# Moving the run boundaries in the group schedule of a three-layer CIN tower: more of the next block's layer 0 put at the end of the earlier run, with matching loads, evacuation lags and transpose positions

A Trainium2 kernel in raw Bass, reviewed for correctness before it was run.

## The reference

~~~python
import numpy as np
import jax
import jax.numpy as jnp
def _softmax(x, axis=-1):
    return jax.nn.softmax(x, axis=axis)
def _gelu(x):
    return jax.nn.gelu(x, approximate=True)
def _silu(x):
    return jax.nn.silu(x)
def _sigmoid(x):
    return jax.nn.sigmoid(x)
def _layernorm(x, axis=-1, eps=1e-05):
    m = jnp.mean(x, axis=axis, keepdims=True)
    v = jnp.var(x, axis=axis, keepdims=True)
    return (x - m) / jnp.sqrt(v + eps)
def _scatter_add(tgt, idx, src, axis=0):
    return tgt.at[idx].add(src)
def _segment_sum(src, seg, n):
    return jax.ops.segment_sum(src, seg, n)
kernel_name = 'mk_dlrm_tower_d1_rec_r8_dd8236'
def setup_inputs(seed: int=0):
    np.random.seed(seed)
    _w = jnp.asarray
    def _rec_inputs():
        import jax
        import jax.numpy as jnp
        _tk = jax.random.key(seed)
        dense_ctx = jax.random.normal(jax.random.fold_in(_tk, 190), (512, 16), jnp.float32)
        ids = jnp.stack([jax.random.randint(jax.random.fold_in(_tk, 200 + f), (512,), 0, v, jnp.int32) for f, v in enumerate([1250, 1000, 1250, 1000, 12500, 1000, 1250, 1250, 1000, 125000, 1250, 125000, 1250, 1000, 1000, 125000, 12500, 125000, 1000, 12500, 125000, 125000, 125000, 12500, 1250, 125000, 1250, 12500, 125000, 125000, 1250, 12500, 12500, 1250, 1250, 1000, 1250, 1250, 12500])], axis=1)
        tbl_0 = 0.05 * jax.random.normal(jax.random.fold_in(_tk, 500 + 0), (1250, 16), jnp.float32)
        tbl_1 = 0.05 * jax.random.normal(jax.random.fold_in(_tk, 500 + 1), (1000, 16), jnp.float32)
        tbl_2 = 0.05 * jax.random.normal(jax.random.fold_in(_tk, 500 + 2), (1250, 16), jnp.float32)
        tbl_3 = 0.05 * jax.random.normal(jax.random.fold_in(_tk, 500 + 3), (1000, 16), jnp.float32)
        tbl_4 = 0.05 * jax.random.normal(jax.random.fold_in(_tk, 500 + 4), (12500, 16), jnp.float32)
        tbl_5 = 0.05 * jax.random.normal(jax.random.fold_in(_tk, 500 + 5), (1000, 16), jnp.float32)
        tbl_6 = 0.05 * jax.random.normal(jax.random.fold_in(_tk, 500 + 6), (1250, 16), jnp.float32)
        tbl_7 = 0.05 * jax.random.normal(jax.random.fold_in(_tk, 500 + 7), (1250, 16), jnp.float32)
        tbl_8 = 0.05 * jax.random.normal(jax.random.fold_in(_tk, 500 + 8), (1000, 16), jnp.float32)
        tbl_9 = 0.05 * jax.random.normal(jax.random.fold_in(_tk, 500 + 9), (125000, 16), jnp.float32)
        tbl_10 = 0.05 * jax.random.normal(jax.random.fold_in(_tk, 500 + 10), (1250, 16), jnp.float32)
        tbl_11 = 0.05 * jax.random.normal(jax.random.fold_in(_tk, 500 + 11), (125000, 16), jnp.float32)
        tbl_12 = 0.05 * jax.random.normal(jax.random.fold_in(_tk, 500 + 12), (1250, 16), jnp.float32)
        tbl_13 = 0.05 * jax.random.normal(jax.random.fold_in(_tk, 500 + 13), (1000, 16), jnp.float32)
        tbl_14 = 0.05 * jax.random.normal(jax.random.fold_in(_tk, 500 + 14), (1000, 16), jnp.float32)
        tbl_15 = 0.05 * jax.random.normal(jax.random.fold_in(_tk, 500 + 15), (125000, 16), jnp.float32)
        tbl_16 = 0.05 * jax.random.normal(jax.random.fold_in(_tk, 500 + 16), (12500, 16), jnp.float32)
        tbl_17 = 0.05 * jax.random.normal(jax.random.fold_in(_tk, 500 + 17), (125000, 16), jnp.float32)
        tbl_18 = 0.05 * jax.random.normal(jax.random.fold_in(_tk, 500 + 18), (1000, 16), jnp.float32)
        tbl_19 = 0.05 * jax.random.normal(jax.random.fold_in(_tk, 500 + 19), (12500, 16), jnp.float32)
        tbl_20 = 0.05 * jax.random.normal(jax.random.fold_in(_tk, 500 + 20), (125000, 16), jnp.float32)
        tbl_21 = 0.05 * jax.random.normal(jax.random.fold_in(_tk, 500 + 21), (125000, 16), jnp.float32)
        tbl_22 = 0.05 * jax.random.normal(jax.random.fold_in(_tk, 500 + 22), (125000, 16), jnp.float32)
        tbl_23 = 0.05 * jax.random.normal(jax.random.fold_in(_tk, 500 + 23), (12500, 16), jnp.float32)
        tbl_24 = 0.05 * jax.random.normal(jax.random.fold_in(_tk, 500 + 24), (1250, 16), jnp.float32)
        tbl_25 = 0.05 * jax.random.normal(jax.random.fold_in(_tk, 500 + 25), (125000, 16), jnp.float32)
        tbl_26 = 0.05 * jax.random.normal(jax.random.fold_in(_tk, 500 + 26), (1250, 16), jnp.float32)
        tbl_27 = 0.05 * jax.random.normal(jax.random.fold_in(_tk, 500 + 27), (12500, 16), jnp.float32)
        tbl_28 = 0.05 * jax.random.normal(jax.random.fold_in(_tk, 500 + 28), (125000, 16), jnp.float32)
        tbl_29 = 0.05 * jax.random.normal(jax.random.fold_in(_tk, 500 + 29), (125000, 16), jnp.float32)
        tbl_30 = 0.05 * jax.random.normal(jax.random.fold_in(_tk, 500 + 30), (1250, 16), jnp.float32)
        tbl_31 = 0.05 * jax.random.normal(jax.random.fold_in(_tk, 500 + 31), (12500, 16), jnp.float32)
        tbl_32 = 0.05 * jax.random.normal(jax.random.fold_in(_tk, 500 + 32), (12500, 16), jnp.float32)
        tbl_33 = 0.05 * jax.random.normal(jax.random.fold_in(_tk, 500 + 33), (1250, 16), jnp.float32)
        tbl_34 = 0.05 * jax.random.normal(jax.random.fold_in(_tk, 500 + 34), (1250, 16), jnp.float32)
        tbl_35 = 0.05 * jax.random.normal(jax.random.fold_in(_tk, 500 + 35), (1000, 16), jnp.float32)
        tbl_36 = 0.05 * jax.random.normal(jax.random.fold_in(_tk, 500 + 36), (1250, 16), jnp.float32)
        tbl_37 = 0.05 * jax.random.normal(jax.random.fold_in(_tk, 500 + 37), (1250, 16), jnp.float32)
        tbl_38 = 0.05 * jax.random.normal(jax.random.fold_in(_tk, 500 + 38), (12500, 16), jnp.float32)
        _rk = jax.random.fold_in(_tk, 7)
        W_top1 = 0.0606339 * jax.random.normal(jax.random.fold_in(_tk, 801), (272, 512), jnp.float32)
        W_top2 = 0.0441942 * jax.random.normal(jax.random.fold_in(_tk, 802), (512, 256), jnp.float32)
        W_top3 = 0.0625 * jax.random.normal(jax.random.fold_in(_tk, 803), (256, 1), jnp.float32)
        b_top1 = jnp.zeros((512,), jnp.float32)
        b_top2 = jnp.zeros((256,), jnp.float32)
        return (dense_ctx, ids, tbl_0, tbl_1, tbl_2, tbl_3, tbl_4, tbl_5, tbl_6, tbl_7, tbl_8, tbl_9, tbl_10, tbl_11, tbl_12, tbl_13, tbl_14, tbl_15, tbl_16, tbl_17, tbl_18, tbl_19, tbl_20, tbl_21, tbl_22, tbl_23, tbl_24, tbl_25, tbl_26, tbl_27, tbl_28, tbl_29, tbl_30, tbl_31, tbl_32, tbl_33, tbl_34, tbl_35, tbl_36, tbl_37, tbl_38, W_top1, b_top1, W_top2, b_top2, W_top3)
    dense_ctx, ids, tbl_0, tbl_1, tbl_2, tbl_3, tbl_4, tbl_5, tbl_6, tbl_7, tbl_8, tbl_9, tbl_10, tbl_11, tbl_12, tbl_13, tbl_14, tbl_15, tbl_16, tbl_17, tbl_18, tbl_19, tbl_20, tbl_21, tbl_22, tbl_23, tbl_24, tbl_25, tbl_26, tbl_27, tbl_28, tbl_29, tbl_30, tbl_31, tbl_32, tbl_33, tbl_34, tbl_35, tbl_36, tbl_37, tbl_38, W_top1, b_top1, W_top2, b_top2, W_top3 = _rec_inputs()
    def _L0_rec_setup():
        import jax, jax.numpy as jnp
        import numpy as np
        B, F0, D = (256, 39, 16)
        LAYER_SIZES = [128, 128, 128]
        key = jax.random.key(seed)
        ks = jax.random.split(key, 1 + 2 * len(LAYER_SIZES))
        inputs = jax.random.normal(ks[0], (B, F0, D), dtype=jnp.float32)
        out = {'inputs': inputs}
        field_nums = [F0]
        for i, size in enumerate(LAYER_SIZES):
            fk = field_nums[-1]
            fan_in = F0 * fk
            scale = np.sqrt(2.0 / (fan_in + size)).astype(np.float32)
            out[f'w{i}'] = jax.random.normal(ks[1 + 2 * i], (F0, fk, size), dtype=jnp.float32) * scale
            out[f'b{i}'] = jnp.zeros((size,), dtype=jnp.float32)
            field_nums.append(size // 2)
        return out
    _L0_rec_all = _L0_rec_setup()
    _L0_rec_in = {k: v for k, v in _L0_rec_all.items() if k in ('w0', 'w1', 'w2', 'b0', 'b1', 'b2')}
    del _L0_rec_all
    return {'dense_ctx': dense_ctx, 'ids': ids, 'tbl_0': tbl_0, 'tbl_1': tbl_1, 'tbl_2': tbl_2, 'tbl_3': tbl_3, 'tbl_4': tbl_4, 'tbl_5': tbl_5, 'tbl_6': tbl_6, 'tbl_7': tbl_7, 'tbl_8': tbl_8, 'tbl_9': tbl_9, 'tbl_10': tbl_10, 'tbl_11': tbl_11, 'tbl_12': tbl_12, 'tbl_13': tbl_13, 'tbl_14': tbl_14, 'tbl_15': tbl_15, 'tbl_16': tbl_16, 'tbl_17': tbl_17, 'tbl_18': tbl_18, 'tbl_19': tbl_19, 'tbl_20': tbl_20, 'tbl_21': tbl_21, 'tbl_22': tbl_22, 'tbl_23': tbl_23, 'tbl_24': tbl_24, 'tbl_25': tbl_25, 'tbl_26': tbl_26, 'tbl_27': tbl_27, 'tbl_28': tbl_28, 'tbl_29': tbl_29, 'tbl_30': tbl_30, 'tbl_31': tbl_31, 'tbl_32': tbl_32, 'tbl_33': tbl_33, 'tbl_34': tbl_34, 'tbl_35': tbl_35, 'tbl_36': tbl_36, 'tbl_37': tbl_37, 'tbl_38': tbl_38, 'W_top1': W_top1, 'b_top1': b_top1, 'W_top2': W_top2, 'b_top2': b_top2, 'W_top3': W_top3, 'L0_rec_w0': _L0_rec_in['w0'], 'L0_rec_w1': _L0_rec_in['w1'], 'L0_rec_w2': _L0_rec_in['w2'], 'L0_rec_b0': _L0_rec_in['b0'], 'L0_rec_b1': _L0_rec_in['b1'], 'L0_rec_b2': _L0_rec_in['b2']}
def reference(dense_ctx, ids, tbl_0, tbl_1, tbl_2, tbl_3, tbl_4, tbl_5, tbl_6, tbl_7, tbl_8, tbl_9, tbl_10, tbl_11, tbl_12, tbl_13, tbl_14, tbl_15, tbl_16, tbl_17, tbl_18, tbl_19, tbl_20, tbl_21, tbl_22, tbl_23, tbl_24, tbl_25, tbl_26, tbl_27, tbl_28, tbl_29, tbl_30, tbl_31, tbl_32, tbl_33, tbl_34, tbl_35, tbl_36, tbl_37, tbl_38, W_top1, b_top1, W_top2, b_top2, W_top3, L0_rec_w0, L0_rec_w1, L0_rec_w2, L0_rec_b0, L0_rec_b1, L0_rec_b2):
    import jax
    import jax.numpy as jnp
    def _L0_rec_ref(inputs, w0, w1, w2, b0, b1, b2):
        import jax, jax.numpy as jnp
        import numpy as np
        B, F0, D = (256, 39, 16)
        LAYER_SIZES = [128, 128, 128]
        x0 = inputs
        xk = inputs
        params = [(w0, b0), (w1, b1), (w2, b2)]
        n_layers = len(params)
        direct = []
        for idx, (W, b) in enumerate(params):
            z = jnp.einsum('bhd,bkd,hks->bsd', x0, xk, W) + b[None, :, None]
            z = jax.nn.relu(z)
            if idx != n_layers - 1:
                half = z.shape[1] // 2
                xk = z[:, :half, :]
                direct.append(z[:, half:, :])
            else:
                direct.append(z)
        logit = jnp.sum(jnp.concatenate(direct, axis=1), axis=-1)
        return logit
    e = jnp.stack([tbl_0[ids[:, 0]], tbl_1[ids[:, 1]], tbl_2[ids[:, 2]], tbl_3[ids[:, 3]], tbl_4[ids[:, 4]], tbl_5[ids[:, 5]], tbl_6[ids[:, 6]], tbl_7[ids[:, 7]], tbl_8[ids[:, 8]], tbl_9[ids[:, 9]], tbl_10[ids[:, 10]], tbl_11[ids[:, 11]], tbl_12[ids[:, 12]], tbl_13[ids[:, 13]], tbl_14[ids[:, 14]], tbl_15[ids[:, 15]], tbl_16[ids[:, 16]], tbl_17[ids[:, 17]], tbl_18[ids[:, 18]], tbl_19[ids[:, 19]], tbl_20[ids[:, 20]], tbl_21[ids[:, 21]], tbl_22[ids[:, 22]], tbl_23[ids[:, 23]], tbl_24[ids[:, 24]], tbl_25[ids[:, 25]], tbl_26[ids[:, 26]], tbl_27[ids[:, 27]], tbl_28[ids[:, 28]], tbl_29[ids[:, 29]], tbl_30[ids[:, 30]], tbl_31[ids[:, 31]], tbl_32[ids[:, 32]], tbl_33[ids[:, 33]], tbl_34[ids[:, 34]], tbl_35[ids[:, 35]], tbl_36[ids[:, 36]], tbl_37[ids[:, 37]], tbl_38[ids[:, 38]]], axis=1)
    z = _L0_rec_ref(e, L0_rec_w0, L0_rec_w1, L0_rec_w2, L0_rec_b0, L0_rec_b1, L0_rec_b2)
    z = z.reshape(z.shape[0], -1)
    h = jnp.concatenate([z, dense_ctx], axis=1)
    h = jnp.maximum(h @ W_top1 + b_top1, 0.0)
    h = jnp.maximum(h @ W_top2 + b_top2, 0.0)
    y = h @ W_top3
    return y
_drawn_inputs = setup_inputs
def setup_inputs(seed=0):
    import zlib
    import numpy as np
    out = dict(_drawn_inputs(seed))
    spreads = {'b_top1': (0.0, 2.0),
     'b_top2': (0.0, 2.0),
     'L0_rec_b0': (0.0, 0.343),
     'L0_rec_b1': (0.0, 0.5),
     'L0_rec_b2': (0.0, 0.8)}
    factors = {'tbl_0': 8.0,
     'tbl_1': 8.0,
     'tbl_2': 8.0,
     'tbl_3': 8.0,
     'tbl_4': 8.0,
     'tbl_5': 8.0,
     'tbl_6': 8.0,
     'tbl_7': 8.0,
     'tbl_8': 8.0,
     'tbl_9': 8.0,
     'tbl_10': 8.0,
     'tbl_11': 8.0,
     'tbl_12': 8.0,
     'tbl_13': 8.0,
     'tbl_14': 8.0,
     'tbl_15': 8.0,
     'tbl_16': 8.0,
     'tbl_17': 8.0,
     'tbl_18': 8.0,
     'tbl_19': 8.0,
     'tbl_20': 8.0,
     'tbl_21': 8.0,
     'tbl_22': 8.0,
     'tbl_23': 8.0,
     'tbl_24': 8.0,
     'tbl_25': 8.0,
     'tbl_26': 8.0,
     'tbl_27': 8.0,
     'tbl_28': 8.0,
     'tbl_29': 8.0,
     'tbl_30': 8.0,
     'tbl_31': 8.0,
     'tbl_32': 8.0,
     'tbl_33': 8.0,
     'tbl_34': 8.0,
     'tbl_35': 8.0,
     'tbl_36': 8.0,
     'tbl_37': 8.0,
     'tbl_38': 8.0,
     'L0_rec_w0': 8.0,
     'L0_rec_w1': 6.084,
     'L0_rec_w2': 4.807,
     'dense_ctx': 8.0}
    for name, (base, spread) in spreads.items():
        noise = np.random.default_rng([zlib.crc32(name.encode()), seed]).standard_normal(out[name].shape)
        drawn = base * np.exp(spread * noise) if base else spread * noise
        out[name] = jnp.asarray(drawn.astype(out[name].dtype))
    for name, factor in factors.items():
        out[name] = (out[name] * factor).astype(out[name].dtype)
    return out
~~~

## The kernel before

This version passed the check below.

~~~python
from contextlib import ExitStack
import concourse.bass as bass
from concourse import mybir
F32 = mybir.dt.float32
F32R = mybir.dt.float32r
I32 = mybir.dt.int32
ALU = mybir.AluOpType
ACT = mybir.ActivationFunctionType
AX_X = mybir.AxisListType.X
P = 128
SPLIT = {0: ((4, 5),), 1: ((4, 5), (10, 11), (14, 15)), 2: ((4, 5), (10, 11), (14, 15))}
P_RING, B_RING = 8, 4
MID = 4
class Group:
    def __init__(self, layer, tiles, block):
        self.layer, self.tiles, self.block, self.slot = layer, tiles, block, None
def cin_tower(nc, dense_ctx, ids, tables, W_top1, b_top1, W_top2, b_top2, W_top3, cin_w, cin_b, out):
    B, DENSE = dense_ctx.shape
    F = len(tables)
    D = tables[0].shape[1]
    S_OUT = cin_w[0].shape[2]
    MAPS = cin_w[1].shape[1]
    H1, H2 = W_top1.shape[1], W_top2.shape[1]
    BT = B // P
    BB = P // 2
    NB = B // BB
    COLS = BB * D
    BANK = 512
    CH = COLS // BANK
    SHIFTS = F // 2 + 1
    SH_PER = P // F
    TILES = {0: -(-SHIFTS // SH_PER), 1: -(-F * MAPS // P), 2: -(-F * MAPS // P)}
    ROWS = {0: [F * SH_PER] * TILES[0]}
    ROWS[1] = ROWS[2] = [min(P, F * MAPS - P * t) for t in range(TILES[1])]
    assert B % P == 0 and MAPS == 64 and S_OUT == P and F % 2 == 1 and D == 16
    STACK = TILES[1] - 1
    pairs = [(t, t + 1) for t in range(0, STACK - 1, 2)]
    GROUPS = {0: [tuple(range(t, min(t + 2, TILES[0]))) for t in range(0, TILES[0], 2)]}
    GROUPS[1] = GROUPS[2] = pairs[:MID] + [(STACK - 1, STACK)] + pairs[MID:]
    assert ROWS[1][STACK] == MAPS and STACK % 2 == 1
    def kind(l, t):
        if l and t == STACK:
            return "stack"
        return "split" if any(t in g for g in SPLIT[l]) else "whole"
    def is_split(g):
        return kind(g.layer, g.tiles[0]) == "split"
    def is_cut(g):
        return any(kind(g.layer, t) != "whole" for t in g.tiles)
    def layer(l, block):
        return [Group(l, g, block) for g in GROUPS[l]]
    def half(b):
        zero, two = layer(0, b + 1)[1:], layer(2, b)
        return zero[:2] + two[:2] + zero[2:] + two[2:] + with_next(b + 1)
    def with_next(b):
        one = layer(1, b)
        return one[:-1] + layer(0, b + 1)[:1] + one[-1:]
    def n_tiles(groups):
        return sum(len(g.tiles) for g in groups)
    def n_cuts(groups):
        return sum(map(is_cut, groups))
    prologue = layer(0, 0) + with_next(0)
    body = half(0) + half(1)
    tail = [g for g in half(0) if (g.layer, g.block) != (0, 2)] + layer(2, 1)
    HALF = len(half(0))
    assert 2 * HALF % P_RING == 0 and P_RING % 2 == 0
    for groups, ahead in ((prologue, len(body) - len(prologue)), (body, 0), (tail, 0)):
        for n, g in enumerate(groups):
            g.slot = 2 * (n + ahead) % P_RING
    class Run:
        def __init__(self, groups, body_no=None):
            self.groups, self.prologue, self.body_no = groups, body_no is None, body_no
            self.g0 = self.t0 = self.c0 = self.b0 = 0
            if body_no is not None:
                self.g0 = len(prologue) + body_no * len(body)
                self.t0 = n_tiles(prologue) + body_no * n_tiles(body)
                self.c0 = n_cuts(prologue) + body_no * n_cuts(body)
                self.b0 = body_no * 2
        def find(self, l, block):
            return [n for n, g in enumerate(self.groups) if (g.layer, g.block) == (l, block)]
        def block(self, n):
            return self.b0 + self.groups[n].block
        def products(self, n):
            return self.g0 + n + 1
        def tiles(self, n, k=0):
            if n < 0:
                return self.t0 - n_tiles(body[len(body) + n + 1:]) - (len(body[n].tiles) - 1 - k)
            return self.t0 + n_tiles(self.groups[:n]) + k + 1
        def cuts(self, n):
            return self.c0 + (n_cuts(self.groups[:n + 1]) if n >= 0 else -n_cuts(body[len(body) + n + 1:]))
        def back(self, n, fits):
            for m in range(n - 1, -1 if self.prologue else -len(pairs) - 1, -1):
                g = self.groups[m] if m >= 0 else body[m]
                for k in reversed(range(len(g.tiles))):
                    if fits(g, k):
                        return m, k
            return None
        def same(self, m):
            return self.groups[m] if m >= 0 else body[m]
    w_at, n_of = {}, {"whole": 0, "split": 0, "stack": 0}
    for l in range(3):
        for t in range(TILES[l]):
            w_at[l, t] = n_of[kind(l, t)]
            n_of[kind(l, t)] += 1
    def tiles_of(what):
        return [(l, t) for l in range(3) for t in range(TILES[l]) if kind(l, t) == what]
    with ExitStack() as ctx:
        def sb(name, shape, dt=F32):
            return ctx.enter_context(nc.sbuf_tensor(name, shape, dt))
        def psum(name, shape):
            return ctx.enter_context(nc.psum_tensor(name, shape, F32))
        def sem(name):
            return ctx.enter_context(nc.semaphore(name))
        x0rep = sb("x0rep", [P, TILES[1], COLS])
        staged = x0rep[:].rearrange("p t c -> p (t c)")
        w_whole = sb("w_whole", [P, n_of["whole"], S_OUT])
        w_high = sb("w_high", [P, n_of["split"], S_OUT], F32R)
        w_low = sb("w_low", [P, n_of["split"], S_OUT], F32R)
        w_stack = sb("w_stack", [P, n_of["stack"], S_OUT], F32R)
        w_stack_low = sb("w_stack_low", [MAPS, n_of["stack"], S_OUT], F32R)
        prod = sb("prod", [P, P_RING, COLS])
        high = sb("high", [P, 2, COLS], F32R)
        low = sb("low", [P, 2, COLS], F32R)
        stack = low[:, 0, :]
        xk = {1: sb("xk1", [P, COLS]), 2: sb("xk2", [P, COLS])}
        x0a = sb("x0a", [P, COLS])
        x0b = sb("x0b", [P, B_RING, COLS])
        direct01 = sb("direct01", [P, COLS])
        emb = sb("emb", [P, F, D])
        turned = sb("turned", [P, 2 * D * BB])
        x0t = turned[0:F, :].rearrange("p (i d b) -> p i d b", i=2, d=D)
        dense_t = turned[MAPS:MAPS + DENSE, 0:B]
        wt_dense = turned[MAPS:MAPS + DENSE, B:B + H1]
        ids_sb = sb("ids_sb", [P, BT, F], I32)
        ident = sb("ident", [P, P])
        sums = sb("sums", [P, 2, B])
        dense_sb = sb("dense_sb", [P, BT, DENSE])
        wt3 = sb("wt3", [P, H2 // P])
        bias = sb("bias", [P, 3 + H1 // P + H2 // P])
        MAIN = B - BB
        y_sb = emb[0:1].rearrange("p f d -> p (f d)")[:, 0:B]
        wt2 = x0a[:].rearrange("p (c m) -> p c m", m=H2)
        mlp = x0b[:].rearrange("p r c -> p (r c)")
        h1 = mlp[:, 0:H1 // P * MAIN].rearrange("p (m n) -> p m n", n=MAIN)
        h2 = mlp[:, H1 // P * MAIN:(H1 + H2) // P * MAIN].rearrange("p (m n) -> p m n", n=MAIN)
        wt1 = mlp[:, B_RING * COLS - 2 * H1:].rearrange("p (c m) -> p c m", m=H1)
        assert H1 // P * H2 == COLS and (H1 + H2) // P * MAIN + 2 * H1 <= B_RING * COLS
        z = [psum(f"z{l}", [P, COLS]) for l in range(3)]
        spare = [psum(f"spare{i}", [P, BANK]) for i in range(2)]
        w0_cols = nc.dram_tensor("w0_cols", (F, 2 * F, S_OUT), F32, kind="Internal").ap()
        w0_rows = nc.dram_tensor("w0_rows", (2 * F, F, S_OUT), F32, kind="Internal").ap()
        x0_dram = nc.dram_tensor("x0_dram", (NB, 2 * F, COLS), F32, kind="Internal").ap()
        s_ids = sem("ids_loaded")
        s_dense = sem("dense_loaded")
        s_wdram = sem("w0_copied")
        s_wraw = sem("cin_weights_loaded")
        s_zero = sem("staging_zeroed")
        s_mlpw = sem("mlp_weights_loaded")
        s_bias = sem("biases_loaded")
        s_ident = sem("identity_made")
        s_wsum = sem("pair_weights_added")
        s_wcopy = sem("whole_weights_copied")
        s_whigh = sem("high_weights_made")
        s_wlow = sem("low_weights_made")
        s_gather = sem("rows_gathered")
        s_turned = sem("transposes_done")
        s_x0t = sem("x0t_copied")
        s_dram = sem("x0_written")
        s_x0a = sem("x0a_loaded")
        s_x0b = [sem(f"x0b{i}_loaded") for i in range(B_RING)]
        s_x0rep = [sem(f"x0rep{t}_loaded") for t in range(TILES[1])]
        s_prod = sem("products_done")
        s_high = sem("highs_done")
        s_low = sem("lows_done")
        s_tile = sem("tiles_contracted")
        s_xk = {1: sem("xk1_ready"), 2: sem("xk2_ready")}
        s_read = [sem(f"z{l}_evacuated") for l in range(3)]
        s_sum01 = sem("direct01_summed")
        s_sum2 = sem("direct2_summed")
        s_dense_turned = sem("dense_transposed")
        s_dense_copied = sem("dense_copied")
        s_mlp_mm = sem("mlp_matmuls_done")
        s_mlp_act = sem("mlp_activated")
        s_out = sem("out_written")
        def block_rows(b):
            if isinstance(b, int):
                return x0_dram[b]
            return x0_dram[bass.ds(b, 1), :, :].rearrange("o r c -> (o r) c")
        RAW = {1: 0, 2: TILES[1] * S_OUT, 0: 2 * TILES[1] * S_OUT}
        RAW_T = RAW[0] + TILES[0] * S_OUT
        def raw(l, t, rows):
            return staged[0:rows, RAW[l] + t * S_OUT:RAW[l] + (t + 1) * S_OUT]
        N_WHOLE, N_HIGH, N_LOW = n_of["whole"], n_of["split"] + 2 * n_of["stack"], n_of["split"] + n_of["stack"]
        blk = ctx.enter_context(nc.Block())
        @blk.sync
        def _(sp):
            sp.dma_start(ids_sb[:], ids.rearrange("(t p) f -> p t f", p=P)).then_inc(s_ids, 16)
            sp.dma_start(dense_sb[:], dense_ctx.rearrange("(t p) f -> p t f", p=P)).then_inc(s_dense, 16)
            full = F * MAPS // P
            for l in (1, 2):
                flat = cin_w[l].rearrange("h k s -> (h k) s")
                dst = staged[:, RAW[l]:RAW[l] + full * S_OUT].rearrange("p (t s) -> p t s", s=S_OUT)
                sp.dma_start(dst, flat[0:full * P, :].rearrange("(t p) s -> p t s", p=P)).then_inc(s_wraw, 16)
                sp.dma_start(raw(l, full, F * MAPS - full * P), flat[full * P:, :]).then_inc(s_wraw, 16)
            def overlapped(b, row, step):
                rows = block_rows(b)[row:row + F, :]
                return bass.AP(rows.tensor, rows.offset, [[COLS, F], [step * COLS, SH_PER], [1, COLS]])
            def load_x0a(b):
                sp.dma_start(x0a[0:F * SH_PER, :], overlapped(b, F, 0)).then_inc(s_x0a, 16)
            def load_x0b(b, t):
                sp.dma_start(x0b[0:F * SH_PER, t % B_RING, :], overlapped(b, SH_PER * t, 1)
                             ).then_inc(s_x0b[t % B_RING], 16)
            def load_x0rep(b, t):
                for j in range(ROWS[1][t] // MAPS):
                    h = 2 * t + j or F
                    row = block_rows(b)[h:h + 1, :]
                    sp.dma_start(x0rep[j * MAPS:(j + 1) * MAPS, t, :],
                                 row.broadcast_to((MAPS, COLS))).then_inc(s_x0rep[t], 16)
            def heads(b):
                load_x0a(b)
                for t in range(B_RING):
                    load_x0b(b, t)
            def third(b, run, block):
                sp.wait_ge(s_prod, run.products(run.find(0, block)[0]))
                for t in range(B_RING, B_RING + 2):
                    load_x0b(b, t)
            def write_x0(bt, rounds):
                sp.wait_ge(s_x0t, rounds)
                for i in range(2):
                    for twice in (1, 0):
                        sp.dma_start(block_rows(bt * 2 + i)[twice * F:(twice + 1) * F, :],
                                     x0t[:, i].rearrange("p d b -> p (d b)")).then_inc(s_dram, 16)
            write_x0(0, D // 4)
            sp.wait_ge(s_dram, 4 * 16)
            heads(0)
            sp.wait_ge(s_wcopy, N_WHOLE)
            sp.wait_ge(s_whigh, N_HIGH)
            sp.wait_ge(s_wlow, N_LOW)
            for g in GROUPS[1]:
                for t in g:
                    load_x0rep(0, t)
                if g[0] + B_RING < TILES[0]:
                    sp.wait_ge(s_prod, g[0] // 2 + 1)
                    for t in range(g[0] + B_RING, min(g[0] + B_RING + 2, TILES[0])):
                        load_x0b(0, t)
            sp.wait_ge(s_prod, len(GROUPS[0]))
            heads(1)
            third(1, Run(prologue), 1)
            def one_half(run, i, turned):
                b = run.b0 + i
                sp.wait_ge(s_prod, run.products(run.find(0, i + 1)[0 if i == 0 else 1]))
                load_x0b(b + 1, B_RING + 2)
                for n, g in zip(run.find(2, i), GROUPS[2]):
                    sp.wait_ge(s_prod, run.products(n))
                    for t in g:
                        load_x0rep(b + 1, t)
                if turned is not None:
                    write_x0(turned, (turned + 1) * (D // 4))
                    sp.wait_ge(s_dram, (turned + 1) * 64)
            with nc.Fori(0, BT - 1, engines=[mybir.EngineType.SP], hint_back_edge=True) as bt:
                run = Run(body, bt)
                one_half(run, 0, bt + 1)
                heads(bt * 2 + 2)
                third(bt * 2 + 2, run, 2)
                one_half(run, 1, None)
                heads(bt * 2 + 3)
                third(bt * 2 + 3, run, 3)
            run = Run(tail, BT - 1)
            one_half(run, 0, None)
            sp.wait_ge(s_prod, run.products(run.find(0, 1)[-1]))
            direct = P - MAPS
            sp.dma_start(wt1[0:direct, 0, :], W_top1[direct:2 * direct, :]).then_inc(s_mlpw, 16)
            sp.dma_start(wt1[direct:P, 0, :], W_top1[0:direct, :]).then_inc(s_mlpw, 16)
            sp.dma_start(wt1[:, 1, :], W_top1[P:2 * P, :]).then_inc(s_mlpw, 16)
            sp.dma_start(wt2[:], W_top2.rearrange("(c p) m -> p c m", p=P)).then_inc(s_mlpw, 16)
            sp.wait_ge(s_mlp_act, 2 * (H1 // P + H2 // P + 1))
            sp.dma_start(out.rearrange("b o -> o b"), y_sb[:]).then_inc(s_out, 16)
            sp.wait_ge(s_out, 16)
        @blk.gpsimd
        def _(pool):
            pool.wait_ge(s_ids, 16)
            def gather(t, column):
                for f in range(F):
                    pool.indirect_dma_start(
                        emb[:, f, :], None, tables[f],
                        bass.IndirectOffsetOnAxis(ap=column(f), axis=0)).then_inc(s_gather, 16)
            for t in range(BT):
                if t:
                    pool.wait_ge(s_turned, t * D // 4)
                gather(t, lambda f: ids_sb[:, t, f:f + 1])
                if t == 0:
                    pool.memset(ident[:], 0.0).then_inc(s_ident, 1)
                    pool.wait_ge(s_ident, 1)
                    pool.affine_select(out=ident[:], in_=ident[:], compare_op=ALU.not_equal, fill=1.0,
                                       base=0, pattern=[[-1, P]], channel_multiplier=1).then_inc(s_ident, 1)
        @blk.scalar
        def _(act):
            act.dma_start(w0_cols[:, 0:F, :], cin_w[0]).then_inc(s_wdram, 16)
            act.dma_start(w0_cols[:, F:, :], cin_w[0]).then_inc(s_wdram, 16)
            act.dma_start(w0_rows[0:F], cin_w[0]).then_inc(s_wdram, 16)
            act.dma_start(w0_rows[F:], cin_w[0]).then_inc(s_wdram, 16)
            act.wait_ge(s_wdram, 4 * 16)
            act.wait_ge(s_zero, 1)
            def load_w0(t, js, at, src, per_h, per_k):
                apart = js if len(js) < SH_PER else [None]
                for j in apart:
                    rows, lo, n = (slice(0, F * SH_PER), 0, SH_PER) if j is None else (
                        slice(j, F * SH_PER, SH_PER), j, 1)
                    act.dma_start(staged[rows, at + t * S_OUT:at + (t + 1) * S_OUT],
                                  bass.AP(src.tensor, (SH_PER * t + lo) * per_k,
                                          [[per_h + per_k, F], [per_k, n], [1, S_OUT]])).then_inc(s_wraw, 16)
            for t in range(TILES[0]):
                js = [j for j in range(SH_PER) if SH_PER * t + j < SHIFTS]
                load_w0(t, js, RAW[0], w0_cols, 2 * F * S_OUT, S_OUT)
                load_w0(t, [j for j in js if t or j], RAW_T, w0_rows, S_OUT, F * S_OUT)
            for l in range(3):
                act.dma_start(bias[:, l:l + 1], cin_b[l].rearrange("(p o) -> p o", o=1)).then_inc(s_bias, 16)
            for m in range(H1 // P):
                act.dma_start(bias[:, 3 + m:4 + m],
                              b_top1[m * P:(m + 1) * P].rearrange("(p o) -> p o", o=1)).then_inc(s_bias, 16)
            for m in range(H2 // P):
                act.dma_start(bias[:, 3 + H1 // P + m:4 + H1 // P + m],
                              b_top2[m * P:(m + 1) * P].rearrange("(p o) -> p o", o=1)).then_inc(s_bias, 16)
            act.dma_start(wt_dense, W_top1[2 * P:2 * P + DENSE, :]).then_inc(s_mlpw, 16)
            for c in range(H2 // P):
                act.dma_start(wt3[:, c:c + 1], W_top3[c * P:(c + 1) * P, :]).then_inc(s_mlpw, 16)
            act.wait_ge(s_wraw, 16 * N_WRAW)
            act.wait_ge(s_wsum, 1)
            for l, t in tiles_of("split"):
                r = ROWS[l][t]
                act.activation(w_high[0:r, w_at[l, t], :], raw(l, t, r), ACT.Copy).then_inc(s_whigh, 1)
            for l, t in tiles_of("stack"):
                for half_rows in (slice(0, MAPS), slice(MAPS, P)):
                    act.activation(w_stack[half_rows, w_at[l, t], :], raw(l, t, MAPS), ACT.Copy
                                   ).then_inc(s_whigh, 1)
            act.wait_ge(s_dense_turned, 1)
            act.activation(dense_t, spare[0][0:DENSE, 0:B], ACT.Copy).then_inc(s_dense_copied, 1)
            def copy_x0t(r, before):
                act.wait_ge(s_turned, before + r + 1)
                act.activation(x0t[:, :, 4 * r:4 * r + 4, :].rearrange("p i d b -> p d i b"),
                               spare[r % 2][0:F, :].rearrange("p (d i b) -> p d i b", d=4, i=2),
                               ACT.Copy).then_inc(s_x0t, 1)
            for r in range(D // 4):
                copy_x0t(r, 0)
            act.wait_ge(s_bias, 16 * (3 + H1 // P + H2 // P))
            def relu(dst, l, rows):
                return act.activation(dst, z[l][rows, :], ACT.Relu, bias=bias[rows, l:l + 1])
            def evacuate(l, tiles, b):
                act.wait_ge(s_tile, tiles)
                maps, rest = slice(0, MAPS), slice(MAPS, P)
                if l < 2:
                    relu(xk[l + 1][maps, :], l, maps)
                    relu(xk[l + 1][rest, :], l, maps).then_inc(s_xk[l + 1], 1)
                    if not isinstance(b, int) or b:
                        act.wait_ge(s_sum01, b)
                    relu(direct01[rest if l == 0 else maps, :], l, rest).then_inc(s_read[l], 1)
                else:
                    relu(z[2][:], l, slice(0, P)).then_inc(s_read[l], 1)
            def groups(run, turn_at, mlp_at=None):
                for n, g in enumerate(run.groups):
                    l = g.layer
                    if n == mlp_at:
                        mlp_part(0, 0, MAIN)
                    if is_cut(g):
                        act.wait_ge(s_prod, run.products(n))
                        user = run.back(n, lambda u, k: is_cut(u) and k == len(u.tiles) - 1)
                        if user:
                            act.wait_ge(s_tile, run.tiles(*user))
                        if is_split(g):
                            act.activation(high[0:ROWS[l][g.tiles[0]]], prod[0:ROWS[l][g.tiles[0]], g.slot:g.slot + 2, :],
                                           ACT.Copy).then_inc(s_high, 1)
                        else:
                            act.activation(stack[0:MAPS, :], prod[0:MAPS, g.slot + 1, :], ACT.Copy
                                           ).then_inc(s_high, 1)
                    m = n - EVACUATE_LAG if not run.prologue and n >= EVACUATE_LAG else n
                    if run.groups[m].layer == 0 and run.groups[m].tiles == GROUPS[0][-1]:
                        evacuate(0, run.tiles(m), run.block(m))
                    if l and g.tiles == GROUPS[l][-1]:
                        evacuate(l, run.tiles(n, 1), run.block(n))
                    if n - COPY_LAG in turn_at:
                        r = turn_at[n - COPY_LAG]
                        before = run.body_no + 1
                        if r == 0:
                            act.wait_ge(s_dram, before * 64)
                        copy_x0t(r, before * (D // 4))
            def mlp_part(part, c0, n):
                done = part * MLP_STEPS
                for m in range(H1 // P):
                    act.wait_ge(s_mlp_mm, done + m + 1)
                    act.activation(h1[:, m, 0:n], spare[m % 2][:, 0:n], ACT.Relu,
                                   bias=bias[:, 3 + m:4 + m]).then_inc(s_mlp_act, 1)
                for m in range(H2 // P):
                    q = H1 // P + m
                    act.wait_ge(s_mlp_mm, done + q + 1)
                    act.activation(h2[:, m, 0:n], spare[q % 2][:, 0:n], ACT.Relu,
                                   bias=bias[:, 3 + q:4 + q]).then_inc(s_mlp_act, 1)
                q = MLP_STEPS - 1
                act.wait_ge(s_mlp_mm, done + q + 1)
                act.activation(y_sb[:, c0:c0 + n], spare[q % 2][0:1, 0:n], ACT.Copy).then_inc(s_mlp_act, 1)
            groups(Run(prologue), {})
            with nc.Fori(0, BT - 1, engines=[mybir.EngineType.Activation], hint_back_edge=True) as bt:
                groups(Run(body, bt), TURN_AT)
            groups(Run(tail, BT - 1), {}, mlp_at=HALF - 1)
            mlp_part(1, MAIN, BB)
        @blk.vector
        def _(dve):
            dve.memset(staged[:, RAW[0]:RAW_T + TILES[0] * S_OUT], 0.0).then_inc(s_zero, 1)
            dve.memset(x0rep[MAPS:P, STACK, :], 0.0).then_inc(s_zero, 1)
            assert RAW_T + TILES[0] * S_OUT <= STACK * COLS
            dve.wait_ge(s_wraw, 16 * N_WRAW)
            n = TILES[0] * S_OUT
            dve.tensor_tensor(staged[:, RAW[0]:RAW[0] + n], staged[:, RAW[0]:RAW[0] + n],
                              staged[:, RAW_T:RAW_T + n], ALU.add).then_inc(s_wsum, 1)
            dve.wait_ge(s_wsum, 1)
            for l, t in tiles_of("whole"):
                r = ROWS[l][t]
                dve.tensor_copy(w_whole[0:r, w_at[l, t], :], raw(l, t, r)).then_inc(s_wcopy, 1)
            dve.wait_ge(s_whigh, N_HIGH)
            for l, t in tiles_of("split"):
                r = ROWS[l][t]
                dve.tensor_tensor(w_low[0:r, w_at[l, t], :], raw(l, t, r),
                                  w_high[0:r, w_at[l, t], :].bitcast(F32), ALU.subtract).then_inc(s_wlow, 1)
            for l, t in tiles_of("stack"):
                dve.tensor_tensor(w_stack_low[:, w_at[l, t], :], raw(l, t, MAPS),
                                  w_stack[0:MAPS, w_at[l, t], :].bitcast(F32), ALU.subtract).then_inc(s_wlow, 1)
            def sum01(b):
                dve.wait_ge(s_read[1], b + 1)
                dve.wait_ge(s_read[0], b + 1)
                dve.tensor_reduce(columns(0, b), direct01[:].rearrange("p (d b) -> p b d", d=D),
                                  AX_X, ALU.add).then_inc(s_sum01, 1)
            def sum2(b):
                dve.wait_ge(s_read[2], b + 1)
                dve.tensor_reduce(columns(1, b), z[2][:].rearrange("p (d b) -> p b d", d=D),
                                  AX_X, ALU.add).then_inc(s_sum2, 1)
            def columns(part, b):
                return sums[:, part, b * BB:(b + 1) * BB] if isinstance(b, int) else sums[:, part, bass.ds(b * BB, BB)]
            def low_part(run, n):
                g = run.groups[n]
                rows = ROWS[g.layer][g.tiles[0]]
                dve.wait_ge(s_high, run.cuts(n))
                if is_split(g):
                    dve.tensor_tensor(low[0:rows], prod[0:rows, g.slot:g.slot + 2, :],
                                      high[0:rows].bitcast(F32), ALU.subtract).then_inc(s_low, 1)
                else:
                    dve.tensor_tensor(stack[MAPS:P, :], prod[0:MAPS, g.slot + 1, :],
                                      stack[0:MAPS, :].bitcast(F32), ALU.subtract).then_inc(s_low, 1)
            def groups(run):
                for n, g in enumerate(run.groups):
                    l, b, size = g.layer, run.block(n), len(g.tiles)
                    rows = ROWS[l][g.tiles[0]]
                    dst = prod[0:rows, g.slot:g.slot + size, :]
                    users = [u for u in (run.back(n, lambda h, k: h.slot + k == g.slot + i)
                                         for i in range(size)) if u]
                    whole = [u for u in users if kind(run.same(u[0]).layer, run.same(u[0]).tiles[u[1]]) == "whole"]
                    if whole:
                        dve.wait_ge(s_tile, run.tiles(*max(whole)))
                    if len(users) > len(whole):
                        dve.wait_ge(s_low, run.cuts(max(u for u in users if u not in whole)[0]))
                    first = g.tiles == GROUPS[l][0]
                    if l == 0:
                        if first:
                            dve.wait_ge(s_x0a, (b + 1) * 16)
                        for t in g.tiles:
                            loads = len(range(t % B_RING, TILES[0], B_RING))
                            dve.wait_ge(s_x0b[t % B_RING], (b * loads + t // B_RING + 1) * 16)
                        at = g.tiles[0] % B_RING
                        in0 = x0b[0:rows, at:at + size, :]
                        in1 = x0a[0:rows, :]
                    else:
                        if first:
                            dve.wait_ge(s_xk[l], b + 1)
                        if l == 1:
                            for t in g.tiles:
                                dve.wait_ge(s_x0rep[t], (b + 1) * 16 * (ROWS[l][t] // MAPS))
                        in0 = x0rep[:, g.tiles[0]:g.tiles[0] + size, :]
                        in1 = xk[l][:]
                    in1 = in1.unsqueeze(1).broadcast_to((rows, size, COLS))
                    dve.tensor_tensor(dst, in0, in1, ALU.mult).then_inc(s_prod, 1)
                    if n and is_cut(run.groups[n - 1]):
                        low_part(run, n - 1)
                    if not run.prologue and l == 2 and g.tiles == GROUPS[l][0]:
                        sum01(b)
                    if not run.prologue and l == 1 and g.tiles == GROUPS[l][3]:
                        sum2(b - 1)
            groups(Run(prologue))
            with nc.Fori(0, BT - 1, engines=[mybir.EngineType.DVE], hint_back_edge=True) as bt:
                groups(Run(body, bt))
            groups(Run(tail, BT - 1))
            sum2(NB - 1)
        @blk.tensor
        def _(pe):
            pe.wait_ge(s_ident, 2)
            pe.wait_ge(s_dense, 16)
            for t in range(BT):
                mm = pe.transpose(spare[0][0:DENSE, t * P:(t + 1) * P], dense_sb[:, t, :], ident[:])
            mm.then_inc(s_dense_turned, 1)
            pe.wait_ge(s_dense_copied, 1)
            def turn(r):
                for i in range(4):
                    mm = pe.transpose(spare[r % 2][0:F, i * P:(i + 1) * P], emb[:, :, 4 * r + i], ident[:])
                mm.then_inc(s_turned, 1)
            pe.wait_ge(s_gather, 16 * F)
            for r in range(D // 4):
                if r >= 2:
                    pe.wait_ge(s_x0t, r - 1)
                turn(r)
            pe.wait_ge(s_wcopy, N_WHOLE)
            pe.wait_ge(s_whigh, N_HIGH)
            pe.wait_ge(s_wlow, N_LOW)
            def contract(l, weights, data, start, stop):
                for c in range(CH):
                    cols = slice(c * BANK, (c + 1) * BANK)
                    mm = pe.matmul(z[l][:, cols], weights, data[:, cols], start=start, stop=stop)
                return mm
            def groups(run, turn_at, mlp_at=None):
                for n, g in enumerate(run.groups):
                    l, b = g.layer, run.block(n)
                    if n == mlp_at:
                        mlp_part(0, 0, MAIN)
                    if g.tiles == GROUPS[l][0]:
                        if l == 2:
                            pe.wait_ge(s_xk[2], b + 1)
                        elif not isinstance(b, int) or b:
                            pe.wait_ge(s_read[l], b)
                    if n in turn_at:
                        r = turn_at[n]
                        if r == 0:
                            pe.wait_ge(s_gather, (run.body_no + 2) * (16 * F))
                        pe.wait_ge(s_x0t, run.body_no * (D // 4) + (D // 4 + r - 1))
                    if not is_split(g):
                        pe.wait_ge(s_prod, run.products(n))
                    for k, t in enumerate(g.tiles):
                        r, w, what = ROWS[l][t], w_at[l, t], kind(l, t)
                        start = t == GROUPS[l][0][0]
                        stop = t == GROUPS[l][-1][-1]
                        if what == "whole":
                            mm = contract(l, w_whole[0:r, w, :], prod[0:r, g.slot + k, :], start, stop)
                        elif what == "stack":
                            pe.wait_ge(s_high, run.cuts(n))
                            contract(l, w_stack_low[:, w, :], stack[0:r, :], False, False)
                            pe.wait_ge(s_low, run.cuts(n))
                            mm = contract(l, w_stack[:, w, :], stack, False, False)
                        else:
                            if k == 0:
                                pe.wait_ge(s_high, run.cuts(n))
                                for j, u in enumerate(g.tiles):
                                    contract(l, w_high[0:r, w_at[l, u], :], high[0:r, j, :], False, False)
                                    contract(l, w_low[0:r, w_at[l, u], :], high[0:r, j, :], False, False)
                                pe.wait_ge(s_low, run.cuts(n))
                            mm = contract(l, w_high[0:r, w, :], low[0:r, k, :], False, False)
                        mm.then_inc(s_tile, 1)
                    if n in turn_at:
                        turn(turn_at[n])
            def mlp_part(part, c0, n):
                done = part * MLP_STEPS
                if part == 0:
                    pe.wait_ge(s_mlpw, 16 * N_MLPW)
                    pe.wait_ge(s_x0t, BT * (D // 4))
                    pe.wait_ge(s_sum2, NB - 1)
                    pe.wait_ge(s_sum01, NB - 1)
                else:
                    pe.wait_ge(s_sum01, NB)
                    pe.wait_ge(s_sum2, NB)
                def free(q):
                    if done + q >= 2:
                        pe.wait_ge(s_mlp_act, done + q - 1)
                for m in range(H1 // P):
                    free(m)
                    ms = slice(m * P, (m + 1) * P)
                    o = spare[m % 2][:, 0:n]
                    pe.matmul(o, wt_dense[:, ms], dense_t[:, c0:c0 + n], start=True, stop=False)
                    pe.matmul(o, wt1[:, 0, ms], sums[:, 0, c0:c0 + n], start=False, stop=False)
                    pe.matmul(o, wt1[:, 1, ms], sums[:, 1, c0:c0 + n], start=False, stop=True).then_inc(s_mlp_mm, 1)
                for m in range(H2 // P):
                    q = H1 // P + m
                    free(q)
                    for c in range(H1 // P):
                        pe.wait_ge(s_mlp_act, done + c + 1)
                        mm = pe.matmul(spare[q % 2][:, 0:n], wt2[:, c, m * P:(m + 1) * P], h1[:, c, 0:n],
                                       start=(c == 0), stop=(c == H1 // P - 1))
                    mm.then_inc(s_mlp_mm, 1)
                q = MLP_STEPS - 1
                free(q)
                for c in range(H2 // P):
                    pe.wait_ge(s_mlp_act, done + H1 // P + c + 1)
                    mm = pe.matmul(spare[q % 2][0:1, 0:n], wt3[:, c:c + 1], h2[:, c, 0:n],
                                   start=(c == 0), stop=(c == H2 // P - 1))
                mm.then_inc(s_mlp_mm, 1)
            groups(Run(prologue), {})
            with nc.Fori(0, BT - 1, engines=[mybir.EngineType.PE], hint_back_edge=True) as bt:
                groups(Run(body, bt), TURN_AT)
            groups(Run(tail, BT - 1), {}, mlp_at=HALF - 1)
            mlp_part(1, MAIN, BB)
TURN_AT = {7 + 2 * r: r for r in range(4)}
EVACUATE_LAG = 2
COPY_LAG = 2
MLP_STEPS = 4 + 2 + 1
N_MLPW = 7
N_WRAW = 4 + 6 + 2 + 5 + 2 + 2
def kernel(**inputs):
    import numpy as _np
    import concourse.bacc as _bacc
    from concourse import mybir as _mybir
    from concourse.bass_utils import run_bass_kernel_spmd as _run
    nc = _bacc.Bacc("TRN2", target_bir_lowering=False, num_devices=1)
    arrays = {}
    def given(name):
        a = _np.ascontiguousarray(inputs[name])
        arrays[f"in_{name}_dram"] = a
        return nc.dram_tensor(f"in_{name}_dram", a.shape, _mybir.dt.from_np(a.dtype), kind="ExternalInput").ap()
    n_tables = inputs["ids"].shape[1]
    out = nc.dram_tensor("out_0_dram", (inputs["ids"].shape[0], 1), _mybir.dt.float32, kind="ExternalOutput").ap()
    cin_tower(nc, given("dense_ctx"), given("ids"), [given(f"tbl_{i}") for i in range(n_tables)],
              given("W_top1"), given("b_top1"), given("W_top2"), given("b_top2"), given("W_top3"),
              [given(f"L0_rec_w{i}") for i in range(3)], [given(f"L0_rec_b{i}") for i in range(3)], out)
    r = _run(nc, [arrays], core_ids=[0])
    return r.results[0]["out_0_dram"]
~~~

## The change

The change puts more of the next block's layer 0 at the end of the earlier run or trip. Three of its four groups (`AHEAD = 3`) now stand there, around the end of layer 1, and the remaining one runs after the first two groups of layer 2 (`REST_AT = 2`); the order of the groups is as before. Those groups give the engines work while layer 1 is evacuated, so that evacuation now also lags by two groups through a per-layer `EVACUATE_LAG`. The code of the `x0b` loads, the `TURN_AT` positions and the index of the first MLP part change to suit the new run boundaries.

~~~diff
--- before.py
+++ after.py
@@ -9,8 +9,9 @@
 AX_X = mybir.AxisListType.X
 P = 128
 SPLIT = {0: ((4, 5),), 1: ((4, 5), (10, 11), (14, 15)), 2: ((4, 5), (10, 11), (14, 15))}
 P_RING, B_RING = 8, 4
+AHEAD, REST_AT = 3, 2
 MID = 4
 class Group:
     def __init__(self, layer, tiles, block):
         self.layer, self.tiles, self.block, self.slot = layer, tiles, block, None
@@ -48,13 +49,13 @@
         return any(kind(g.layer, t) != "whole" for t in g.tiles)
     def layer(l, block):
         return [Group(l, g, block) for g in GROUPS[l]]
     def half(b):
-        zero, two = layer(0, b + 1)[1:], layer(2, b)
-        return zero[:2] + two[:2] + zero[2:] + two[2:] + with_next(b + 1)
+        two = layer(2, b)
+        return two[:REST_AT] + layer(0, b + 1)[AHEAD:] + two[REST_AT:] + with_next(b + 1)
     def with_next(b):
-        one = layer(1, b)
-        return one[:-1] + layer(0, b + 1)[:1] + one[-1:]
+        one, zero = layer(1, b), layer(0, b + 1)
+        return one[:-1] + zero[:1] + one[-1:] + zero[1:AHEAD]
     def n_tiles(groups):
         return sum(len(g.tiles) for g in groups)
     def n_cuts(groups):
         return sum(map(is_cut, groups))
@@ -218,12 +219,13 @@
             def heads(b):
                 load_x0a(b)
                 for t in range(B_RING):
                     load_x0b(b, t)
-            def third(b, run, block):
-                sp.wait_ge(s_prod, run.products(run.find(0, block)[0]))
-                for t in range(B_RING, B_RING + 2):
-                    load_x0b(b, t)
+            def rest_of_x0b(b, run, block):
+                for n, g in zip(run.find(0, block), GROUPS[0][B_RING // 2:]):
+                    sp.wait_ge(s_prod, run.products(n))
+                    for t in g:
+                        load_x0b(b, t)
             def write_x0(bt, rounds):
                 sp.wait_ge(s_x0t, rounds)
                 for i in range(2):
                     for twice in (1, 0):
@@ -243,13 +245,11 @@
                     for t in range(g[0] + B_RING, min(g[0] + B_RING + 2, TILES[0])):
                         load_x0b(0, t)
             sp.wait_ge(s_prod, len(GROUPS[0]))
             heads(1)
-            third(1, Run(prologue), 1)
+            rest_of_x0b(1, Run(prologue), 1)
             def one_half(run, i, turned):
                 b = run.b0 + i
-                sp.wait_ge(s_prod, run.products(run.find(0, i + 1)[0 if i == 0 else 1]))
-                load_x0b(b + 1, B_RING + 2)
                 for n, g in zip(run.find(2, i), GROUPS[2]):
                     sp.wait_ge(s_prod, run.products(n))
                     for t in g:
                         load_x0rep(b + 1, t)
@@ -259,12 +259,12 @@
             with nc.Fori(0, BT - 1, engines=[mybir.EngineType.SP], hint_back_edge=True) as bt:
                 run = Run(body, bt)
                 one_half(run, 0, bt + 1)
                 heads(bt * 2 + 2)
-                third(bt * 2 + 2, run, 2)
+                rest_of_x0b(bt * 2 + 2, run, 2)
                 one_half(run, 1, None)
                 heads(bt * 2 + 3)
-                third(bt * 2 + 3, run, 3)
+                rest_of_x0b(bt * 2 + 3, run, 3)
             run = Run(tail, BT - 1)
             one_half(run, 0, None)
             sp.wait_ge(s_prod, run.products(run.find(0, 1)[-1]))
             direct = P - MAPS
@@ -370,13 +370,13 @@
                                            ACT.Copy).then_inc(s_high, 1)
                         else:
                             act.activation(stack[0:MAPS, :], prod[0:MAPS, g.slot + 1, :], ACT.Copy
                                            ).then_inc(s_high, 1)
-                    m = n - EVACUATE_LAG if not run.prologue and n >= EVACUATE_LAG else n
-                    if run.groups[m].layer == 0 and run.groups[m].tiles == GROUPS[0][-1]:
-                        evacuate(0, run.tiles(m), run.block(m))
-                    if l and g.tiles == GROUPS[l][-1]:
-                        evacuate(l, run.tiles(n, 1), run.block(n))
+                    for m, h in enumerate(run.groups[:n + 1]):
+                        lag = EVACUATE_LAG[h.layer]
+                        if h.tiles == GROUPS[h.layer][-1] and n == (m if run.prologue and h.layer == 0
+                                                                    else min(m + lag, len(run.groups) - 1)):
+                            evacuate(h.layer, run.tiles(m, len(h.tiles) - 1), run.block(m))
                     if n - COPY_LAG in turn_at:
                         r = turn_at[n - COPY_LAG]
                         before = run.body_no + 1
                         if r == 0:
@@ -398,9 +398,9 @@
                 act.activation(y_sb[:, c0:c0 + n], spare[q % 2][0:1, 0:n], ACT.Copy).then_inc(s_mlp_act, 1)
             groups(Run(prologue), {})
             with nc.Fori(0, BT - 1, engines=[mybir.EngineType.Activation], hint_back_edge=True) as bt:
                 groups(Run(body, bt), TURN_AT)
-            groups(Run(tail, BT - 1), {}, mlp_at=HALF - 1)
+            groups(Run(tail, BT - 1), {}, mlp_at=HALF - AHEAD)
             mlp_part(1, MAIN, BB)
         @blk.vector
         def _(dve):
             dve.memset(staged[:, RAW[0]:RAW_T + TILES[0] * S_OUT], 0.0).then_inc(s_zero, 1)
@@ -587,12 +587,12 @@
                 mm.then_inc(s_mlp_mm, 1)
             groups(Run(prologue), {})
             with nc.Fori(0, BT - 1, engines=[mybir.EngineType.PE], hint_back_edge=True) as bt:
                 groups(Run(body, bt), TURN_AT)
-            groups(Run(tail, BT - 1), {}, mlp_at=HALF - 1)
+            groups(Run(tail, BT - 1), {}, mlp_at=HALF - AHEAD)
             mlp_part(1, MAIN, BB)
-TURN_AT = {7 + 2 * r: r for r in range(4)}
-EVACUATE_LAG = 2
+TURN_AT = {4 + 2 * r: r for r in range(4)}
+EVACUATE_LAG = {0: 2, 1: 2, 2: 0}
 COPY_LAG = 2
 MLP_STEPS = 4 + 2 + 1
 N_MLPW = 7
 N_WRAW = 4 + 6 + 2 + 5 + 2 + 2
~~~

## The check

The check is the build for the chip, then a run in the instruction-level simulator with its race detector on. The run must end, and the outputs must be finite and agree with the reference within bounds. The ways it can end:

A. it passes
B. a data race: two accesses to the same memory (SBUF, PSUM or DRAM) that nothing orders, a PSUM bank conflict among them
C. a semaphore race: a wait that different increments can meet, or an increment or clear that is not ordered with a wait and can change what the wait sees
D. deadlock or hang: instructions wait on each other for ever, whether the build finds the cycle, the simulator stops, or the run times out
E. NaN or inf turns up in an output or on the way
F. wrong values: finite, but they differ from the reference by more than the check allows
G. a read of memory that was never written or still holds another tile's data, or an access out of bounds
H. the build refuses the kernel: no space, an operand or instruction that the hardware rules do not allow, or a check of the builder such as low-precision accumulation
I. the chip stops the program with an error

## The review, before the run

Sizes: B=512, NB=8, BT=4. `GROUPS[0]` is (0,1),(2,3),(4,5),(6,), and layers 1 and 2 have ten groups each. A half is 2+1+8+13 = 24 groups, the body 48, the prologue 17 and the tail 31. `2 * HALF % P_RING` is 0. Prologue slots use ahead=31, so its last group has slot 6 and the body starts at slot 0.

**Least trusted place: the end of a run.** `with_next` now ends with `zero[1:AHEAD]`, which is (2,3),(4,5). `SPLIT[0]` holds (4,5), so the last group of the prologue (16) and of the body (47) is a cut group. Formerly the last group was layer 1's (16,17), which is whole.

The vector engine makes the low half one group late: `if n and is_cut(run.groups[n - 1]): low_part(run, n - 1)`. At n=0 the test is false, and no call follows the last group of a run. The low part of prologue group 16 is therefore never issued.

Counts:
- Prologue cuts are groups 2, 6, 8, 10, 12 and 16, so `run.cuts(16)` is 6.
- Low parts issued follow groups 3, 7, 9, 11 and 13, so `s_low` stops at 5.
- PE at prologue group 16 passes `s_high` ≥ 6, because ACT makes that high part. It then stops at `pe.wait_ge(s_low, run.cuts(n))`, which needs 6.
- DVE enters the body. Groups 0, 1 and 2 reuse the slots of prologue groups 13, 14 and 15, which PE has finished. `s_xk[2]` ≥ 1 comes from ACT at n=16, after its high copy.
- DVE at body group 3 (L2 (4,5), slot 6) finds its slot's user at m=-1, `body[47]`, of kind split. It waits for `s_low` ≥ `run.cuts(-1)` = c0 = 6.

Only DVE increments `s_low`, and its next low part comes after product 4. DVE waits on itself. ACT and SP wait for product 3, and PE for the low part. Nothing can release them. The trip boundary at group 47 has the same gap, while group 23 is served at n=24.

**Other places, checked:**
- x0b reloads: `rest_of_x0b` pairs `find(0, block)` with (4,5),(6,). Tiles 4,5 load after the (0,1) product and tile 6 after the (2,3) product, which are the right ring slots. Prologue waits are groups 13 and 15; body waits are 20, 22 and 44, 46. Safe.
- `heads` for the next block follows the last layer 2 product, after the (6,) product that last reads `x0a` and slot 2. Safe.
- z0: the first group of the next block waits `s_read[0]` ≥ b, and evacuation runs at n=4. In the prologue it runs at n=3, before group 13. Safe.
- z1 and xk2: evacuation at n=23, 47 or prologue 16 waits for `s_tile` of the (16,17) group. By then the older xk2 readers are done. Safe.
- z2: `sum2(b-1)` precedes the last layer 1 product, which precedes `s_xk[2]`. This order is unchanged.
- direct01: `evacuate` waits `s_sum01` ≥ b before it overwrites. Safe.
- Tail: dropping three groups puts layer 2 of block 7 at index 21 = `HALF - AHEAD`. ACT runs the MLP part before the lagged layer 1 evacuation at n=22. That MLP part needs only sums of blocks 0–6, so there is no cycle, only delay.
- MLP weights alias `x0a` and ring slot 3, loaded after the (6,) product of block 7. Safe.
- Turns at 4, 6, 8, 10 have copies two groups later, and the `write_x0` wait counts all four. Safe.
- Shapes, dtypes and PSUM use (6 + 2 banks) are unchanged. No race was found in the prologue or in body groups 0–2, so the stall comes first.

Were the stall absent, the missing subtraction would give stale lows and a precision fault, but execution cannot get that far.

Chances: A 3%, B 2%, C 2%, D 90%, E 0.5%, F 1%, G 0.5%, H 1%, I 0%.

Forecast: D.

## The result

The version deadlocked.

~~~text
DeadlockException: Deadlock detected!
simulate(): machine quiescent with 14 timeline(s) still parked — deadlock:
  core 0 I-1783: parked on SemWait { wait: SyncWait { sync_type: semaphore, id: 143, ant_name: Some("lows_done"), wait_mode: sem_ge_reg, wait_value: None, wait_reg: Some("DVE_tmp_1780") }, receive_overhead_ns: 7 }
  core 0 I-1785: parked on DeviceAcquire { device: Engine { engine: DVE, component: WAIT_STAGE }, role: OTHER, parts: DeviceParts { mask: 65535, mode: 0 } }
  core 0 I-2410: parked on DeviceAcquire { device: Engine { engine: PE, component: WAIT_STAGE }, role: OTHER, parts: DeviceParts { mask: 65535, mode: 0 } }
  core 0 I-2410: parked on SemWait { wait: SyncWait { sync_type: semaphore, id: 143, ant_name: Some("lows_done"), wait_mode: sem_ge_imm, wait_value: Some(6), wait_reg: None }, receive_overhead_ns: 29 }
  core 0 I-2411: parked on DeviceAcquire { device: Engine { engine: PE, component: WAIT_STAGE }, role: OTHER, parts: DeviceParts { mask: 65535, mode: 0 } }
  core 0 I-2412: parked on DeviceAcquire { device: Engine { engine: PE, component: WAIT_STAGE }, role: OTHER, parts: DeviceParts { mask: 65535, mode: 0 } }
  core 0 I-2413: parked on DeviceAcquire { device: Engine { engine: PE, component: WAIT_STAGE }, role: OTHER, parts: DeviceParts { mask: 65535, mode: 0 } }
  core 0 I-2415: parked on DeviceAcquire { device: Engine { engine: PE, component: WAIT_STAGE }, role: OTHER, parts: DeviceParts { mask: 65535, mode: 0 } }
  core 0 I-3313: parked on SemWait { wait: SyncWait { sync_type: semaphore, id: 141, ant_name: Some("products_done"), wait_mode: sem_ge_reg, wait_value: None, wait_reg: Some("SP_tmp_187") }, receive_overhead_ns: 0 }
  core 0 I-3394: parked on SemWait { wait: SyncWait { sync_type: semaphore, id: 141, ant_name: Some("products_done"), wait_mode: sem_ge_reg, wait_value: None, wait_reg: Some("Activation_tmp_1332") }, receive_overhead_ns: 4 }
  core 0 I-997: parked on SemWait { wait: SyncWait { sync_type: semaphore, id: 113, ant_name: Some("transposes_done"), wait_mode: sem_ge_imm, wait_value: Some(8), wait_reg: None }, receive_overhead_ns: 8 }
  Core 0: DVE waits for an instruction of its own.
  The program has branches, so an instruction said to be still to come may never run.
  Core 0: DVE is stuck at I-1783 (TensorTensor, kernel.py:477): lows_done (Sem143) is 5 and must be >= 6. DVE I-1791 (TensorTensor, kernel.py:441) would add 1, but comes 4 instructions after this wait, on the same engine; 28 more instructions would add to it.
[cut]
~~~

## The repair

A later version passed the same check. Against the failing version:

~~~diff
--- before.py
+++ after.py
@@ -434,7 +434,7 @@
             def columns(part, b):
                 return sums[:, part, b * BB:(b + 1) * BB] if isinstance(b, int) else sums[:, part, bass.ds(b * BB, BB)]
             def low_part(run, n):
-                g = run.groups[n]
+                g = run.same(n)
                 rows = ROWS[g.layer][g.tiles[0]]
                 dve.wait_ge(s_high, run.cuts(n))
                 if is_split(g):
@@ -475,7 +475,7 @@
                         in1 = xk[l][:]
                     in1 = in1.unsqueeze(1).broadcast_to((rows, size, COLS))
                     dve.tensor_tensor(dst, in0, in1, ALU.mult).then_inc(s_prod, 1)
-                    if n and is_cut(run.groups[n - 1]):
+                    if (n or not run.prologue) and is_cut(run.same(n - 1)):
                         low_part(run, n - 1)
                     if not run.prologue and l == 2 and g.tiles == GROUPS[l][0]:
                         sum01(b)
~~~

## Which parts matter

Each of these was run through the same check:

- only the part of the repair at lines 437 to 437 (from `g = run.groups[n]`) of the failing version: deadlocked, as before
- only the part of the repair at lines 478 to 478 (from `if n and is_cut(run.groups[n - 1]):`) of the failing version: gave wrong values ("output 0 (512, 1): relative error 2.675e-02 (under 2e-2 is asked for); farthest at (451, 0): 44.67627716064453 for 38.789005279541016")

## Why

**The fault.** The vector engine makes the low half of a cut group one group late, and the guard drops that step at the start of every run:

`if n and is_cut(run.groups[n - 1]):`

At n=0 the guard is false, and no low part follows the last group of a run. This was harmless while each run ended in a whole group: `with_next` used to end with `one[-1:]`, the layer 1 group (16,17). The change ends it with `zero[1:AHEAD]`, that is layer 0 groups (2,3) and (4,5), and `SPLIT[0]` names (4,5). The prologue and the body now end in a cut group whose low part is never issued.

**The counts.** The prologue has 17 groups. Its cut groups are 2, 6, 8, 10, 12 and 16. Low parts follow groups 3, 7, 9, 11 and 13, so `s_low` stops at 5.

**Order on DVE.** In code order DVE issues the product of prologue group 16, then enters the first trip and issues products 0, 1 and 2. Body group 3 is layer 2 (4,5) in slot 6. The last user of slot 6 is `body[-1]`, which is split, so before its product DVE waits for `s_low` ≥ `run.cuts(-1)` = 6. The next increment of `s_low` in DVE's order is the low part of group 3, issued after the product of group 4. DVE therefore waits at line 477 for an increment that stands later in its own stream: "lows_done (Sem143) is 5 and must be >= 6", with the next one at line 441, "4 instructions after this wait, on the same engine". That later increment belongs to another group anyway.

**The other engines.**
- PE still stands at prologue group 16, at `pe.wait_ge(s_low, run.cuts(n))`. The dump shows this as an immediate wait of 6 on `lows_done`.
- ACT and SP wait on `products_done`. By the code each next needs the product of body group 3, the 21st, and DVE has made 20.
- The gather queue waits for `transposes_done` ≥ 8. PE's turns in the body would raise it.

**The repair.** Line 478 becomes `if (n or not run.prologue) and is_cut(run.same(n - 1)):`. It issues the missing low part at the first group of each body trip and of the tail. `run.same(-1)` is `body[-1]`. On the first trip that stands for prologue group 16: both are layer 0, tiles (4,5), slot 6.

Line 437 becomes `g = run.same(n)`. It decides which group the helper works on when n is −1. In `Run(body)`, `run.groups[-1]` already is `body[-1]`, so nothing changes there. In `Run(tail)`, `run.groups[-1]` is the tail's own last group, layer 2 (16,17), which is whole. The helper then takes the stack branch, which reads slot 5 of `prod` instead of slots 6 and 7. It increments `s_low` all the same, so PE goes on with a wrong `low`.

**What the partial runs decide.** Line 437 alone deadlocked as before, because the guard still skips the call. Line 478 alone removed the deadlock and gave wrong values, farthest at row 451. The tail's first low part belongs to the last body trip's final group: b0 = 4 plus block 3 is block 7, rows 448 to 511, and 451 lies among them. Both lines are needed. Together they restore the missing work rather than silence the check.

**Not settled.** The failing run never reached the later trip boundaries, so their gap is read from the code. Only the farthest row of the wrong-value run is shown, so that the error is confined to block 7 is inferred.

## On a chip

The chip would hang too: DVE waits for a count that only a later instruction on DVE itself could raise, so the wait can never be met. This rests on the code and its counts; the Trainium skill's page "Debugging Trainium Hangs" lists unsatisfiable semaphore waits among the usual causes of a hang, and no chip run is shown.

## The review in hindsight

The review was right. The deciding step was to ask what kind of group now ends a run and to hold that against the one-group-late call: "At n=0 the test is false, and no call follows the last group of a run." It then counted six cuts against five low parts and placed DVE's self-wait at body group 3. The tool's 5 against 6 and the product line 477 confirm this.

The runs contradict no step of it: "The trip boundary at group 47 has the same gap" holds for the failing version. It says nothing of the helper's `g = run.groups[n]` with n = −1, a call that the failing version never makes and that matters only once the guard is mended. In `Run(tail)` that index means the tail's own last group, not the body's. The run with only the guard repaired gave wrong values, farthest in the block that this low part serves. The review's remark about "stale lows" supposes a missing subtraction, whereas that run performs one for the wrong group. The forecast did not depend on it.

## What to carry to other kernels

When a software-pipelined schedule is reordered, check what kind of step now stands last in each run or trip. Work deferred to the next step has to cross the boundary, and a guard such as `if n` drops it there. Count increments against waits over the prologue and the first trip, with real numbers. Then follow a previous-step index of −1 into every helper: in a list that is not the loop body it can silently name another step, so the counts can match while the data is wrong.
